# A change to a kernel

A Trainium2 kernel in Tile for eight cores. Each change is traced through the code before it is run; then its result is given, and at the end why.

## The inputs

From the reference program:

~~~python
kernel_name = 'mk_seq_preln_d1_jaxref_r8_ea5418'
~~~

The reference program's inputs, by name, type and shape, before any split over the cores:

~~~text
L0_attn_x: bfloat16 [2, 1024, 256]
L0_attn_W_K: bfloat16 [16, 128, 256]
L0_attn_W_Q: bfloat16 [16, 128, 256]
L0_attn_W_V: bfloat16 [16, 128, 256]
L0_attn_W_O: bfloat16 [256, 2048]
L0_ffn_router_weight: bfloat16 [32, 256]
L0_ffn_e_score_correction_bias: bfloat16 [32]
L0_ffn_gate_proj: bfloat16 [32, 128, 256]
L0_ffn_up_proj: bfloat16 [32, 128, 256]
L0_ffn_down_proj: bfloat16 [32, 256, 128]
L0_ffn_shared_gate: bfloat16 [256, 256]
L0_ffn_shared_up: bfloat16 [256, 256]
L0_ffn_shared_down: bfloat16 [256, 256]
~~~

## The kernel

This version passes the check below. Lines that stand in the diff are not repeated here, as marked.

~~~python
# ... lines 1 to 15 stand in the diff
    nc = tc.nc
    x = ins["L0_attn_x"].rearrange("b t d -> (b t) d")
    out = outs[0].rearrange("b t d -> (b t) d")
    wq = ins["L0_attn_W_Q"].rearrange("h i d -> (h i) d")
    wk = ins["L0_attn_W_K"].rearrange("h i d -> (h i) d")
    wv = ins["L0_attn_W_V"].rearrange("h i d -> (h i) d")
    wo = ins["L0_attn_W_O"]
    rw = ins["L0_ffn_router_weight"]
    rb = ins["L0_ffn_e_score_correction_bias"]
    wg = ins["L0_ffn_gate_proj"].rearrange("e i d -> (e i) d")
# ... lines 26 to 45 stand in the diff
            return t
# ... lines 47 to 337 stand in the diff
~~~

## The check

Each version is built for the chip and then run in the instruction-level simulator with its race detector on. The run must end, and the outputs must be finite and agree with the reference within bounds. A version can fail by a data race, a semaphore race, a deadlock, NaN or inf, wrong values, a read of memory that it has not written, or a refusal by the build. The simulator fills memory that was never written with NaN and refuses most reads of bytes that still belong to an earlier tile. Tile gives a tile its slot at its first write; tiles of one tag take their slots in the order in which the code first writes them, while other ready work may be reordered; a deadlock over slots is found when the kernel is built. The race detector takes semaphore waits and drains, with what follows from them, as order. Queue order serves between TensorE's matmuls and transposes, except in the row-tile case below; on another engine it does not order a compute instruction's write after an earlier compute instruction's read, whatever the distance. It also counts as data races, when nothing orders them, two engines on one PSUM bank and 32-partition quadrant, reads included; two matmuls from different row tiles of one tiling mode into one bank and quadrant; and two Pool instructions in which different Q7 cores both read or both write the same 16 partitions, the cores being counted from each operand's start partition. A wait on an engine's compute instruction covers its earlier compute instructions. Most reads of SBUF or PSUM bytes last written under another tensor's name are refused, padding included.

## Change 1, to the kernel above

~~~diff
--- before.py
+++ after.py
@@ -1,15 +1,17 @@
 import concourse.bass as bass
 from concourse import mybir
 from concourse.masks import make_identity
+from contextlib import ExitStack
 BF = mybir.dt.bfloat16
 F32 = mybir.dt.float32
 FH = mybir.dt.float16
-SHIFT = -3.0
 ALU = mybir.AluOpType
 ACTF = mybir.ActivationFunctionType
 AX = mybir.AxisListType
+ENG = mybir.EngineType
 RG = [list(range(8))]
 SCALE = 128 ** -0.5
+SHIFT = -3.0
 def input_shard_spec():
     return {}
 def kernel(tc, ins, outs):
@@ -26,20 +28,22 @@
     wu = ins["L0_ffn_up_proj"].rearrange("e i d -> (e i) d")
     wd = ins["L0_ffn_down_proj"].rearrange("e h i -> (e h) i")
     sg, su, sd = ins["L0_ffn_shared_gate"], ins["L0_ffn_shared_up"], ins["L0_ffn_shared_down"]
+    V, A, G, PE = nc.vector, nc.scalar, nc.gpsimd, nc.tensor
     pid = nc.sync.partition_id()
-    gpid = nc.gpsimd.partition_id()
-    from contextlib import ExitStack
     with ExitStack() as ctx:
         cp = ctx.enter_context(tc.sbuf_pool(name="cp", bufs=1))
-        wk2 = ctx.enter_context(tc.sbuf_pool(name="wk2", bufs=2))
+        w2 = ctx.enter_context(tc.sbuf_pool(name="w2", bufs=2))
+        hp = ctx.enter_context(tc.sbuf_pool(name="hp", bufs=4))
         dr = ctx.enter_context(tc.tile_pool(name="dr", bufs=1, space=bass.MemoryType.DRAM))
-        pm = ctx.enter_context(tc.psum_pool(name="pm", bufs=2))
+        pS = ctx.enter_context(tc.psum_pool(name="pS", bufs=3))
+        pZ = ctx.enter_context(tc.psum_pool(name="pZ", bufs=3))
+        pM = ctx.enter_context(tc.psum_pool(name="pM", bufs=2))
+        ctx.enter_context(tc.manual_schedule(engines={ENG.PE, ENG.Activation, ENG.DVE, ENG.Pool, ENG.SP}))
         xs = []
         for c in range(4):
             t = cp.tile([128, 4, 256], BF, name=f"x{c}")
-            nc.scalar.dma_start(out=t[:], in_=x[c * 512:(c + 1) * 512, :].rearrange("(j p) d -> p j d", p=128))
+            A.dma_start(out=t[:], in_=x[c * 512:(c + 1) * 512, :].rearrange("(j p) d -> p j d", p=128))
             xs.append(t)
-        wT = {}
         def loadT(name, src, rows, cols):
             t = cp.tile([128, cols // 128, rows], BF, name=name)
             nc.sync.dma_start_transpose(out=t[:], in_=src)
@@ -47,291 +51,392 @@
         wqT = loadT("wqT", wq[bass.ds(pid * 256, 256), :], 256, 256)
         wkT = loadT("wkT", wk[bass.ds(pid * 256, 256), :], 256, 256)
         wvT = loadT("wvT", wv[bass.ds(pid * 256, 256), :], 256, 256)
+        woT = loadT("woT", wo[:, bass.ds(pid * 256, 256)], 256, 256)
         mine = cp.tile([128, 3072], BF, name="mine")
         nc.sync.dma_start_transpose(out=mine[:, 0:1024].rearrange("p (a r) -> p a r", a=2), in_=wg[bass.ds(pid * 512, 512), :])
         nc.sync.dma_start_transpose(out=mine[:, 1024:2048].rearrange("p (a r) -> p a r", a=2), in_=wu[bass.ds(pid * 512, 512), :])
         nc.sync.dma_start_transpose(out=mine[:, 2048:3072].rearrange("p (a r) -> p a r", a=1), in_=wd[bass.ds(pid * 1024, 1024), :])
-        woT = loadT("woT", wo[:, bass.ds(pid * 256, 256)], 256, 256)
-        rwT = loadT("rwT", rw[:, :], 32, 256)
-        sgT = loadT("sgT", sg[:, :], 256, 256)
-        suT = loadT("suT", su[:, :], 256, 256)
-        sdT = loadT("sdT", sd[:, :], 256, 256)
         xo = cp.tile([128, 2, 256], BF, name="xo")
         xv = x.rearrange("(T cc rp) d -> cc rp T d", T=2, cc=2)
         for cc in range(2):
-            nc.gpsimd.dma_start(out=xo[cc * 64:(cc + 1) * 64, :, :], in_=xv[cc][bass.ds(gpid * 64, 64), :, :])
+            nc.sync.dma_start(out=xo[cc * 64:(cc + 1) * 64, :, :], in_=xv[cc][bass.ds(pid * 64, 64), :, :])
         bias = cp.tile([128, 32], BF, name="bias")
-        nc.gpsimd.dma_start(out=bias[:], in_=rb.rearrange("(o e) -> o e", o=1).broadcast_to([128, 32]))
+        nc.sync.dma_start(out=bias[:], in_=rb.rearrange("(o e) -> o e", o=1).broadcast_to([128, 32]))
+        shn = []
+        for nm, src in (("sgn", sg), ("sun", su), ("sdn", sd)):
+            t = cp.tile([128, 2, 256], BF, name=nm)
+            A.dma_start(out=t[:], in_=src.rearrange("(a p) d -> p a d", p=128))
+            shn.append(t)
+        rwn = cp.tile([32, 256], BF, name="rwn")
+        A.dma_start(out=rwn[:], in_=rw[:, :])
+        identh = cp.tile([128, 128], FH, name="identh")
+        make_identity(nc, identh[:])
+        mhalf = cp.tile([128, 4], F32, name="mhalf")
+        G.memset(mhalf[:], -0.5)
+        shift = cp.tile([128, 1], F32, name="shift")
+        G.memset(shift[:], SHIFT)
         ident = cp.tile([128, 128], BF, name="ident")
         make_identity(nc, ident[:])
-        identh = cp.tile([128, 128], FH, name="identh")
-        make_identity(nc, identh[:])
-        identf = cp.tile([128, 128], F32, name="identf")
-        make_identity(nc, identf[:])
-        shift = cp.tile([128, 1], F32, name="shift")
-        nc.gpsimd.memset(shift[:], SHIFT)
-        mhalf = cp.tile([128, 4], F32, name="mhalf")
-        nc.gpsimd.memset(mhalf[:], -0.5)
         vx = []
         for c in range(4):
             t = cp.tile([128, 4, 2, 129], FH, name=f"vx{c}")
-            nc.gpsimd.memset(t[:, :, :, 128:129], 1.0)
+            G.memset(t[:, :, :, 128:129], 1.0)
             vx.append(t)
-        gall = cp.tile([128, 8, 3072], BF, name="gall")
-        with tc.collective(replica_groups=RG, shared_outs=[gall[:]], sems=1, stream="w") as cc_:
-            (recv,) = cc_.sems
-            inc = cc_.remote_dma_broadcast_einops(gall[:], mine[:], remote_sem=recv, repeat="R p f -> S p R f")
-            cc_.wait_inc(recv, inc, acquire=[gall[:]])
-        xT, qT, kT = [], [], []
-        def ln_chunk(c, ps):
-            st = wk2.tile([128, 4, 6], F32, name="st")
-            mv = wk2.tile([128, 4, 2], F32, name="mv")
-            ve = wk2.tile([128, 4], F32, name="ve")
-            rs = wk2.tile([128, 4], F32, name="rs")
-            xn = wk2.tile([128, 4, 256], FH, name="xn")
+        identf = cp.tile([128, 128], F32, name="identf")
+        tri = cp.tile([128, 8, 8], F32, name="tri")
+        rwf = cp.tile([128, 2, 32], F32, name="rwf")
+        biasf = cp.tile([128, 32], F32, name="biasf")
+        rall = cp.tile([128, 32], F32, name="rall")
+        def late_consts():
+            make_identity(nc, identf[:])
+            G.memset(tri[:], 1.0)
+            G.affine_select(out=tri[:], in_=tri[:], compare_op=ALU.is_gt, fill=0.0, base=0,
+                            pattern=[[1, 8], [-1, 8]], channel_multiplier=0)
+            G.tensor_copy(biasf[:], bias[:])
+        xT = [cp.tile([128, 2, 512], FH, name=f"xT{c}") for c in range(4)]
+        qT = [cp.tile([128, 2, 512], FH, name=f"qT{c}") for c in range(4)]
+        kT = [cp.tile([128, 2, 512], FH, name=f"kT{c}") for c in range(4)]
+        lnst = {}
+        def ln_stats(c):
+            st = w2.tile([128, 4, 6], F32, name="st")
+            mv = w2.tile([128, 4, 2], F32, name="mv")
+            ve = w2.tile([128, 4], F32, name="ve")
+            rs = w2.tile([128, 4], F32, name="rs")
             for j in range(4):
-                nc.vector.bn_stats(out=st[:, j, :], in_=xs[c][:, j, :])
+                V.bn_stats(out=st[:, j, :], in_=xs[c][:, j, :])
             for j in range(4):
-                nc.vector.bn_aggr(out=mv[:, j, :], in_=st[:, j, :])
-            nc.vector.tensor_scalar_add(ve[:], mv[:, :, 1], 1e-5)
-            nc.gpsimd.tensor_tensor(out=rs[:], in0=ve[:], in1=mhalf[:], op=ALU.pow)
+                V.bn_aggr(out=mv[:, j, :], in_=st[:, j, :])
+            V.tensor_scalar_add(ve[:], mv[:, :, 1], 1e-5)
+            G.tensor_tensor(out=rs[:], in0=ve[:], in1=mhalf[:], op=ALU.pow)
+            lnst[c] = (mv, rs)
+        def ln_apply(c):
+            mv, rs = lnst[c]
+            xn = w2.tile([128, 4, 256], FH, name="xn")
             for j in range(4):
-                nc.vector.tensor_scalar(out=xn[:, j, :], in0=xs[c][:, j, :], scalar1=mv[:, j, 0:1], scalar2=rs[:, j:j + 1],
-                                        op0=ALU.subtract, op1=ALU.mult)
-            t = cp.tile([128, 2, 512], FH, name=f"xT{c}")
-            p = pm.tile([128, 2, 512], FH, name="m")
+                V.tensor_scalar(out=xn[:, j, :], in0=xs[c][:, j, :], scalar1=mv[:, j, 0:1], scalar2=rs[:, j:j + 1],
+                                op0=ALU.subtract, op1=ALU.mult)
+            p = pM.tile([128, 2, 512], FH, name="m")
             for j in range(4):
                 for kb in range(2):
-                    nc.tensor.transpose(p[:, kb, j * 128:(j + 1) * 128], xn[:, j, kb * 128:(kb + 1) * 128], identh[:])
-            nc.vector.tensor_copy(t[:], p[:])
-            xT.append(t)
-        def qkv_chunk(c, ps):
-            for w, lst, nm, eng in ((wqT, qT, "q", "a"), (wkT, kT, "k", "v")):
-                p = ps.tile([128, 2, 512], F32, name="S")
+                    PE.transpose(p[:, kb, j * 128:(j + 1) * 128], xn[:, j, kb * 128:(kb + 1) * 128], identh[:])
+            V.tensor_copy(xT[c][:], p[:])
+        def qkv_unit(c, u):
+            p = pS.tile([128, 512], F32, name="S")
+            if u < 4:
+                w, dst = ((wqT, qT), (wkT, kT))[u // 2]
+                h = u % 2
+                for kb in range(2):
+                    PE.matmul(p[:], lhsT=w[:, kb, h * 128:(h + 1) * 128], rhs=xT[c][:, kb, :], start=kb == 0, stop=kb == 1)
+                A.copy(dst[c][:, h, :], p[:])
+            else:
+                for jj in range(2):
+                    j = (u - 4) * 2 + jj
+                    for kb in range(2):
+                        PE.matmul(p[:, jj * 256:(jj + 1) * 256], lhsT=xT[c][:, kb, j * 128:(j + 1) * 128], rhs=wvT[:, kb, :],
+                                  start=kb == 0, stop=kb == 1)
+                V.tensor_copy(vx[c][:, (u - 4) * 2:(u - 3) * 2, :, 0:128], p[:].rearrange("p (j h e) -> p j h e", j=2, h=2))
+        shT = []
+        def shared_T(i):
+            p = pM.tile([128, 2, 256], BF, name="m")
+            for a in range(2):
+                for kb in range(2):
+                    PE.transpose(p[:, kb, a * 128:(a + 1) * 128], shn[i][:, a, kb * 128:(kb + 1) * 128], ident[:])
+            t = cp.tile([128, 2, 256], BF, name=f"shT{i}")
+            A.copy(t[:], p[:])
+            shT.append(t)
+        def router_T():
+            p = pM.tile([128, 2, 32], BF, name="m")
+            for kb in range(2):
+                PE.transpose(p[:, kb, :], rwn[:, kb * 128:(kb + 1) * 128], ident[0:32, 0:32])
+            A.copy(rwf[:], p[:])
+        def s_step(c, h, u):
+            s = pS.tile([128, 512], F32, name="S")
+            e = hp.tile([128, 512], FH, name="P")
+            P = []
+            off = 0
+            if u < 0:
+                kbs = [(c - 1, u + 4)]
+            else:
+                kbs = [(c, 0)] if u == 0 else [(c, 1)] if u == 1 else [(c, 2), (c, 3)]
+            for kc, kb in kbs:
+                q0 = kb if kc == c else 0
+                n = 512 - q0 * 128
+                PE.matmul(s[:, off:off + n], lhsT=kT[kc][:, h, kb * 128:(kb + 1) * 128], rhs=qT[c][:, h, q0 * 128:],
+                          start=True, stop=True)
+                P.append((e, off, kc, kb, q0))
+                off += n
+            A.activation(out=e[:, 0:off], in_=s[:, 0:off], func=ACTF.Exp, scale=SCALE, bias=shift[:])
+            if u == 2:
+                dv = e[:, 0:512].rearrange("p (a b) -> p a b", a=2)[:, :, 0:128]
+                G.affine_select(out=dv, in_=dv, compare_op=ALU.is_ge, fill=0.0, base=0,
+                                pattern=[[0, 2], [1, 128]], channel_multiplier=-1)
+            elif u >= 0:
+                dv = e[:, 0:128]
+                G.affine_select(out=dv, in_=dv, compare_op=ALU.is_ge, fill=0.0, base=0,
+                                pattern=[[1, 128]], channel_multiplier=-1)
+            return P
+        zst = {}
+        def av_step(c, h, P):
+            for e, off, kc, kb, q0 in P:
+                for qt in range(q0, 4):
+                    b = qt // 2
+                    first = (c, h, b) not in zst
+                    if first:
+                        zst[(c, h, b)] = pZ.tile([128, 2, 129], F32, name="z")
+                    z = zst[(c, h, b)]
+                    PE.matmul(z[:, qt % 2, :], lhsT=e[:, off + (qt - q0) * 128:off + (qt - q0 + 1) * 128],
+                              rhs=vx[kc][:, kb, h, :], start=first, stop=(kc == c and kb == qt), skip_group_check=True)
+        zsb = {}
+        def z_evac(c, h, b):
+            z = zst.pop((c, h, b))
+            i = (c * 2 + h) * 4 + b * 2
+            r = rall[:, i:i + 2].unsqueeze(2)
+            V.reciprocal(r, z[:, :, 128:129])
+            zs = w2.tile([128, 2, 128], FH, name=f"zs{b}")
+            V.tensor_tensor(out=zs[:], in0=z[:, :, 0:128], in1=r.to_broadcast([128, 2, 128]), op=ALU.mult)
+            zsb[(c, h, b)] = zs
+        zTs = {}
+        def z_tr(c, h):
+            p = pM.tile([128, 512], FH, name="m")
+            for qt in range(4):
+                PE.transpose(p[:, qt * 128:(qt + 1) * 128], zsb[(c, h, qt // 2)][:, qt % 2, :], identh[:])
+            zT = w2.tile([128, 512], FH, name=f"zT{h}")
+            V.tensor_copy(zT[:], p[:])
+            zTs[(c, h)] = zT
+        parts = [cp.tile([128, 4, 256], FH, name=f"part{c}") for c in range(4)]
+        def oproj(c, hf):
+            p = pS.tile([128, 512], F32, name="S")
+            for q in range(2):
+                qt = hf * 2 + q
                 for h in range(2):
-                    for kb in range(2):
-                        nc.tensor.matmul(p[:, h, :], lhsT=w[:, kb, h * 128:(h + 1) * 128], rhs=xT[c][:, kb, :],
-                                         start=kb == 0, stop=kb == 1)
-                t = cp.tile([128, 2, 512], FH, name=f"{nm}T{c}")
-                if eng == "a":
-                    nc.scalar.copy(t[:], p[:])
-                else:
-                    nc.vector.tensor_copy(t[:], p[:])
-                lst.append(t)
-            p = ps.tile([128, 4, 256], F32, name="S")
-            for j in range(4):
-                for kb in range(2):
-                    nc.tensor.matmul(p[:, j, :], lhsT=xT[c][:, kb, j * 128:(j + 1) * 128], rhs=wvT[:, kb, :],
-                                     start=kb == 0, stop=kb == 1)
-            nc.vector.tensor_copy(vx[c][:, :, :, 0:128], p[:].rearrange("p j (h e) -> p j h e", h=2))
-        def attn_chunk(c, ps, pz, pp):
-            zTs = []
-            for h in range(2):
-                P = []
-                if c % 2:
-                    for pr in range(2):
-                        s = ps.tile([128, 2, 512], F32, name="S")
-                        for i in range(2):
-                            kb = pr * 2 + i
-                            nc.tensor.matmul(s[:, i, :], lhsT=kT[c - 1][:, h, kb * 128:(kb + 1) * 128], rhs=qT[c][:, h, :],
-                                             start=True, stop=True)
-                        e = pp.tile([128, 1024], FH, name=f"P{pr}")
-                        nc.scalar.activation(out=e[:], in_=s[:].rearrange("p a b -> p (a b)"), func=ACTF.Exp, scale=SCALE, bias=shift[:])
-                        P += [(e, 0, c - 1, pr * 2, 0), (e, 512, c - 1, pr * 2 + 1, 0)]
-                for pr in range(2):
-                    s = ps.tile([128, 1024], F32, name="S")
-                    off = 0
-                    e = pp.tile([128, 1024], FH, name=f"D{pr}")
-                    for i in range(2):
-                        kb = pr * 2 + i
-                        n = 512 - kb * 128
-                        nc.tensor.matmul(s[:, off:off + n], lhsT=kT[c][:, h, kb * 128:(kb + 1) * 128], rhs=qT[c][:, h, kb * 128:],
-                                         start=True, stop=True)
-                        P.append((e, off, c, kb, kb))
-                        off += n
-                    nc.scalar.activation(out=e[:, 0:off], in_=s[:, 0:off], func=ACTF.Exp, scale=SCALE, bias=shift[:])
-                    step = 512 - pr * 256
-                    dv = e[:, 0:2 * step].rearrange("p (a b) -> p a b", a=2)[:, :, 0:128]
-                    nc.gpsimd.affine_select(out=dv, in_=dv, compare_op=ALU.is_ge, fill=0.0, base=0,
-                                            pattern=[[0, 2], [1, 128]], channel_multiplier=-1)
-                z = pz.tile([128, 2, 512], F32, name="z")
-                seen = set()
-                for n, (e, off, kc, kb, q0) in enumerate(P):
-                    for qt in range(q0, 4):
-                        b = qt // 2
-                        o = (qt % 2) * 129
-                        nc.tensor.matmul(z[:, b, o:o + 129], lhsT=e[:, off + (qt - q0) * 128:off + (qt - q0 + 1) * 128],
-                                         rhs=vx[kc][:, kb, h, :], start=b not in seen, stop=(kc == c and kb == qt),
-                                         skip_group_check=True)
-                        seen.add(b)
-                zv = z[:, :, 0:258].rearrange("p b (q e) -> p b q e", q=2)
-                r = wk2.tile([128, 2, 2, 1], F32, name="r")
-                nc.vector.reciprocal(r[:], zv[:, :, :, 128:129])
-                zs = wk2.tile([128, 4, 128], FH, name="zs")
-                nc.vector.tensor_tensor(out=zs[:].rearrange("p (b q) e -> p b q e", b=2), in0=zv[:, :, :, 0:128],
-                                        in1=r[:].to_broadcast([128, 2, 2, 128]), op=ALU.mult)
-                p = pm.tile([128, 512], FH, name="m")
-                for qt in range(4):
-                    nc.tensor.transpose(p[:, qt * 128:(qt + 1) * 128], zs[:, qt, :], identh[:])
-                zT = wk2.tile([128, 512], FH, name=f"zT{h}")
-                nc.vector.tensor_copy(zT[:], p[:])
-                zTs.append(zT)
-            p = ps.tile([128, 4, 256], F32, name="S")
-            for qt in range(4):
-                for h in range(2):
-                    nc.tensor.matmul(p[:, qt, :], lhsT=zTs[h][:].rearrange("p (a f) -> p f a", f=4)[:, qt, :], rhs=woT[:, h, :],
-                                     start=h == 0, stop=h == 1)
-            part = cp.tile([128, 4, 256], FH, name=f"part{c}")
-            nc.vector.tensor_copy(part[:], p[:])
-            return part
+                    PE.matmul(p[:, q * 256:(q + 1) * 256], lhsT=zTs[(c, h)][:].rearrange("p (a f) -> p f a", f=4)[:, qt, :],
+                              rhs=woT[:, h, :], start=h == 0, stop=h == 1)
+            V.tensor_copy(parts[c][:, hf * 2:hf * 2 + 2, :].rearrange("p a b -> p (a b)"), p[:])
         res = [cp.tile([128, 256], FH, name=f"res{T}") for T in range(2)]
-        def reduce_chunk(c, part):
+        def reduce_chunk(c):
+            part = parts[c]
             dst = res[c // 2][(c % 2) * 64:(c % 2) * 64 + 64, :]
-            with tc.collective(replica_groups=RG, shared_outs=[dst], shared_ins=[part[:]], sems=1) as cc_:
+            with tc.collective(replica_groups=RG, shared_outs=[dst], shared_ins=[part[:]], sems=1, stream=f"r{c}") as cc_:
                 (recv,) = cc_.sems
                 inc = cc_.remote_dma_broadcast_einops(dst, part[:], remote_sem=recv, reduce="R (S t) j d -> S (t j) d",
                                                       op=ALU.add)
                 cc_.wait_inc(recv, inc, acquire=[dst], acquire_for_writing=[part[:]])
-        rwf = cp.tile([128, 2, 32], F32, name="rwf")
-        nc.gpsimd.tensor_copy(rwf[:], rwT[:])
-        biasf = cp.tile([128, 32], F32, name="biasf")
-        nc.gpsimd.tensor_copy(biasf[:], bias[:])
-        def route(T):
+        info = [{}, {}]
+        def route_a(T):
             x1 = cp.tile([128, 256], F32, name=f"x1_{T}")
-            nc.vector.tensor_tensor(out=x1[:], in0=res[T][:], in1=xo[:, T, :], op=ALU.add)
-            st = wk2.tile([128, 6], F32, name="st2")
-            mv = wk2.tile([128, 2], F32, name="mv2")
-            ve = wk2.tile([128, 1], F32, name="ve2")
-            rs = wk2.tile([128, 1], F32, name="rs2")
-            nc.vector.bn_stats(out=st[:], in_=x1[:])
-            nc.vector.bn_aggr(out=mv[:], in_=st[:])
-            nc.vector.tensor_scalar_add(ve[:], mv[:, 1:2], 1e-5)
-            nc.gpsimd.tensor_tensor(out=rs[:], in0=ve[:], in1=mhalf[:, 0:1], op=ALU.pow)
-            xn = wk2.tile([128, 256], F32, name="xn2")
-            nc.vector.tensor_scalar(out=xn[:], in0=x1[:], scalar1=mv[:, 0:1], scalar2=rs[:], op0=ALU.subtract, op1=ALU.mult)
-            p = pm.tile([128, 2, 128], F32, name="m")
+            V.tensor_tensor(out=x1[:], in0=res[T][:], in1=xo[:, T, :], op=ALU.add)
+            st = w2.tile([128, 6], F32, name="st2")
+            mv = w2.tile([128, 2], F32, name="mv2")
+            ve = w2.tile([128, 1], F32, name="ve2")
+            rs = w2.tile([128, 1], F32, name="rs2")
+            V.bn_stats(out=st[:], in_=x1[:])
+            V.bn_aggr(out=mv[:], in_=st[:])
+            V.tensor_scalar_add(ve[:], mv[:, 1:2], 1e-5)
+            G.tensor_tensor(out=rs[:], in0=ve[:], in1=mhalf[:, 0:1], op=ALU.pow)
+            xn = w2.tile([128, 256], F32, name="xn2")
+            V.tensor_scalar(out=xn[:], in0=x1[:], scalar1=mv[:, 0:1], scalar2=rs[:], op0=ALU.subtract, op1=ALU.mult)
+            info[T].update(x1=x1, xn=xn)
+        def route_b(T):
+            xn = info[T]["xn"]
+            p = pM.tile([128, 2, 128], F32, name="m")
             for kb in range(2):
-                nc.tensor.transpose(p[:, kb, :], xn[:, kb * 128:(kb + 1) * 128], identf[:])
-            xnf = wk2.tile([128, 2, 128], F32, name="xnf")
+                PE.transpose(p[:, kb, :], xn[:, kb * 128:(kb + 1) * 128], identf[:])
+            xnf = w2.tile([128, 2, 128], F32, name="xnf")
             xnb = cp.tile([128, 2, 128], BF, name=f"xnb{T}")
-            nc.vector.tensor_copy(xnb[:], p[:])
-            nc.vector.tensor_copy(xnf[:], p[:])
-            lg = pm.tile([128, 32], F32, name="m")
+            V.tensor_copy(xnf[:], p[:])
+            V.tensor_copy(xnb[:], p[:])
+            info[T].update(xnf=xnf, xnb=xnb)
+        def route_c(T):
+            xnf = info[T]["xnf"]
+            lg = pM.tile([128, 32], F32, name="m")
             for kb in range(2):
-                nc.tensor.matmul(lg[:], lhsT=xnf[:, kb, :], rhs=rwf[:, kb, :], start=kb == 0, stop=kb == 1)
-            en = wk2.tile([128, 32], F32, name="en")
-            nc.scalar.activation(out=en[:], in_=lg[:], func=ACTF.Exp, scale=-1.0)
-            V = nc.vector
-            den = wk2.tile([128, 32], F32, name="den")
+                PE.matmul(lg[:], lhsT=xnf[:, kb, :], rhs=rwf[:, kb, :], start=kb == 0, stop=kb == 1)
+            en = w2.tile([128, 32], F32, name="en")
+            A.activation(out=en[:], in_=lg[:], func=ACTF.Exp, scale=-1.0)
+            info[T].update(en=en)
+        def route_d(T):
+            en = info[T]["en"]
+            den = w2.tile([128, 32], F32, name="den")
             V.tensor_scalar_add(den[:], en[:], 1.0)
-            sc = wk2.tile([128, 32], F32, name="sc")
+            sc = w2.tile([128, 32], F32, name="sc")
             V.reciprocal(sc[:], den[:])
-            sb = wk2.tile([128, 32], F32, name="sb")
+            sb = w2.tile([128, 32], F32, name="sb")
             V.tensor_tensor(out=sb[:], in0=sc[:], in1=biasf[:], op=ALU.add)
             s4 = sb[:].rearrange("p (g a b) -> p g a b", g=8, a=2)
-            mx = wk2.tile([128, 8, 2], F32, name="mx")
-            sm = wk2.tile([128, 8, 2], F32, name="sm")
+            mx = w2.tile([128, 8, 2], F32, name="mx")
+            sm = w2.tile([128, 8, 2], F32, name="sm")
             V.tensor_tensor(out=mx[:], in0=s4[:, :, :, 0], in1=s4[:, :, :, 1], op=ALU.max)
             V.tensor_tensor(out=sm[:], in0=s4[:, :, :, 0], in1=s4[:, :, :, 1], op=ALU.add)
-            g1 = wk2.tile([128, 8], F32, name="g1")
-            g2 = wk2.tile([128, 8], F32, name="g2")
-            gs = wk2.tile([128, 8], F32, name="gs")
+            g1 = w2.tile([128, 8], F32, name="g1")
+            g2 = w2.tile([128, 8], F32, name="g2")
+            gs = w2.tile([128, 8], F32, name="gs")
             V.tensor_tensor(out=g1[:], in0=mx[:, :, 0], in1=mx[:, :, 1], op=ALU.add)
             V.tensor_tensor(out=g2[:], in0=sm[:, :, 0], in1=sm[:, :, 1], op=ALU.max)
             V.tensor_tensor(out=gs[:], in0=g1[:], in1=g2[:], op=ALU.max)
-            ga = wk2.tile([128, 8, 8], F32, name="ga")
-            gb = wk2.tile([128, 8, 8], F32, name="gb")
+            ga = w2.tile([128, 8, 8], F32, name="ga")
+            gb = w2.tile([128, 8, 8], F32, name="gb")
             gi = gs[:].unsqueeze(2).to_broadcast([128, 8, 8])
             gj = gs[:].unsqueeze(1).to_broadcast([128, 8, 8])
             V.tensor_tensor(out=ga[:], in0=gj, in1=gi, op=ALU.is_gt)
             V.tensor_tensor(out=gb[:], in0=gj, in1=gi, op=ALU.is_equal)
             V.tensor_tensor(out=gb[:], in0=gb[:], in1=tri[:], op=ALU.mult)
             V.tensor_tensor(out=ga[:], in0=ga[:], in1=gb[:], op=ALU.add)
-            rk = wk2.tile([128, 8], F32, name="rk")
+            rk = w2.tile([128, 8], F32, name="rk")
             V.tensor_reduce(out=rk[:], in_=ga[:], axis=AX.X, op=ALU.add)
-            gm = wk2.tile([128, 8], F32, name="gm")
+            gm = w2.tile([128, 8], F32, name="gm")
             V.tensor_scalar(out=gm[:], in0=rk[:], scalar1=3.5, scalar2=None, op0=ALU.is_lt)
-            ms = wk2.tile([128, 8, 4], F32, name="ms")
+            ms = w2.tile([128, 8, 4], F32, name="ms")
             V.tensor_tensor(out=ms[:], in0=sb[:].rearrange("p (g e) -> p g e", g=8),
                             in1=gm[:].unsqueeze(2).to_broadcast([128, 8, 4]), op=ALU.mult)
             msf = ms[:].rearrange("p g e -> p (g e)")
             V.tensor_scalar_add(msf, msf, 0.0)
-            m8 = wk2.tile([128, 8], F32, name="m8")
+            m8 = w2.tile([128, 8], F32, name="m8")
             V.max(out=m8[:], in_=msf)
-            mr = wk2.tile([128, 32], F32, name="mr")
+            mr = w2.tile([128, 32], F32, name="mr")
             V.match_replace(out=mr[:], in_to_replace=m8[:], in_values=msf, imm_value=-3e38)
-            w = wk2.tile([128, 32], F32, name="w")
+            w = w2.tile([128, 32], F32, name="w")
             V.tensor_scalar(out=w[:], in0=mr[:], scalar1=-2e38, scalar2=None, op0=ALU.is_lt)
             V.tensor_tensor(out=w[:], in0=w[:], in1=sc[:], op=ALU.mult)
-            ws = wk2.tile([128, 1], F32, name="ws")
+            ws = w2.tile([128, 1], F32, name="ws")
             V.tensor_reduce(out=ws[:], in_=w[:], axis=AX.X, op=ALU.add)
             V.tensor_scalar_add(ws[:], ws[:], 1e-20)
             V.reciprocal(ws[:], ws[:])
-            cb = wk2.tile([128, 32], BF, name="cb")
+            cb = w2.tile([128, 32], BF, name="cb")
             V.tensor_scalar(out=cb[:], in0=w[:], scalar1=ws[:], scalar2=2.5, op0=ALU.mult, op1=ALU.mult)
-            pt = pm.tile([32, 128], BF, name="m")
-            nc.tensor.transpose(pt[:], cb[:], ident[:])
-            ct = wk2.tile([32, 128], BF, name="ct")
+            info[T].update(cb=cb)
+        def route_e(T):
+            pt = pM.tile([32, 128], BF, name="m")
+            PE.transpose(pt[:], info[T]["cb"][:], ident[:])
+            ct = w2.tile([32, 128], BF, name="ct")
             V.tensor_copy(ct[:], pt[:])
             cd = dr.tile([1, 4096], BF, name=f"cd{T}")
             nc.sync.dma_start(out=cd[:].rearrange("o (e t) -> (o e) t", e=32), in_=ct[:])
             cB = cp.tile([128, 32, 128], BF, name=f"cB{T}")
             nc.sync.dma_start(out=cB[:].rearrange("p e t -> p (e t)"), in_=cd[:].broadcast_to([128, 4096]))
-            return x1, xnb, cB
-        tri = cp.tile([128, 8, 8], F32, name="tri")
-        nc.gpsimd.memset(tri[:], 1.0)
-        nc.gpsimd.affine_select(out=tri[:], in_=tri[:], compare_op=ALU.is_gt, fill=0.0, base=0,
-                                pattern=[[1, 8], [-1, 8]], channel_multiplier=0)
-        with tc.psum_pool(name="ps", bufs=2) as ps, tc.psum_pool(name="pz", bufs=1) as pz, tc.sbuf_pool(name="pp", bufs=2) as pp:
-            info = [None, None]
-            for b in range(2):
-                for c in (2 * b, 2 * b + 1):
-                    ln_chunk(c, ps)
-                    qkv_chunk(c, ps)
-                for c in (2 * b, 2 * b + 1):
-                    part = attn_chunk(c, ps, pz, pp)
-                    reduce_chunk(c, part)
-                if b == 0:
-                    info[0] = route(0)
-        with tc.psum_pool(name="pf", bufs=2, reuse_waits="tile") as pf, tc.sbuf_pool(name="hp", bufs=3) as hp:
-            for T in range(2):
-                if T == 1:
-                    info[1] = route(1)
-                x1, xnb, cB = info[T]
-                y = pf.tile([128, 256], F32, name="y")
-                steps = [(None, 2)] + [(R, 4) for R in range(8)]
-                for si, (R, ne) in enumerate(steps):
-                    g = pf.tile([128, 512], F32, name="g")
-                    u = pf.tile([128, 512], F32, name="u")
-                    n = ne * 128
-                    for e in range(ne):
-                        for kb in range(2):
-                            lw = sgT[:, kb, e * 128:(e + 1) * 128] if R is None else gall[:, R, kb * 512 + e * 128:kb * 512 + (e + 1) * 128]
-                            nc.tensor.matmul(g[:, e * 128:(e + 1) * 128], lhsT=lw, rhs=xnb[:, kb, :], start=kb == 0, stop=kb == 1)
-                    for e in range(ne):
-                        for kb in range(2):
-                            lw = suT[:, kb, e * 128:(e + 1) * 128] if R is None else gall[:, R, 1024 + kb * 512 + e * 128:1024 + kb * 512 + (e + 1) * 128]
-                            nc.tensor.matmul(u[:, e * 128:(e + 1) * 128], lhsT=lw, rhs=xnb[:, kb, :], start=kb == 0, stop=kb == 1)
-                    s = hp.tile([128, 512], BF, name="s")
-                    nc.scalar.activation(out=s[:, 0:n], in_=g[:, 0:n], func=ACTF.Silu)
-                    hh = hp.tile([128, 512], BF, name="hh")
-                    nc.vector.tensor_tensor(out=hh[:, 0:n], in0=s[:, 0:n], in1=u[:, 0:n], op=ALU.mult)
-                    if R is not None:
-                        hc = hp.tile([128, 512], BF, name="hc")
-                        nc.vector.tensor_tensor(out=hc[:], in0=hh[:], in1=cB[:, R * 4:(R + 1) * 4, :].rearrange("p e t -> p (e t)"), op=ALU.mult)
-                        hh = hc
-                    for e in range(ne):
-                        rhs = sdT[:, e, :] if R is None else gall[:, R, 2048 + e * 256:2048 + (e + 1) * 256]
-                        nc.tensor.matmul(y[:], lhsT=hh[:, e * 128:(e + 1) * 128], rhs=rhs,
-                                         start=si == 0 and e == 0, stop=si == 8 and e == 3)
-                o = wk2.tile([128, 256], BF, name="o")
-                nc.vector.tensor_tensor(out=o[:], in0=y[:], in1=x1[:], op=ALU.add)
-                oall = cp.tile([128, 8, 256], BF, name=f"oall{T}")
-                with tc.collective(replica_groups=RG, shared_outs=[oall[:]], sems=1) as cc_:
-                    (recv,) = cc_.sems
-                    inc = cc_.remote_dma_broadcast_einops(oall[:], o[:], remote_sem=recv, repeat="R p f -> S p R f")
-                    cc_.wait_inc(recv, inc, acquire=[oall[:]])
-                ov = out.rearrange("(T cc R p) d -> T cc p R d", T=2, cc=2, R=8)
-                for cc in range(2):
-                    eng = nc.sync if cc == 0 else nc.scalar
-                    eng.dma_start(out=ov[T, cc], in_=oall[cc * 64:(cc + 1) * 64, :, :])
+            info[T].update(cB=cB)
+        ylive = {}
+        def gu_step(T, R):
+            ne = 2 if R is None else 4
+            n = ne * 128
+            xnb = info[T]["xnb"]
+            g = pS.tile([128, 512], F32, name="S")
+            u = pZ.tile([128, 512], F32, name="z")
+            for dst, si, base in ((g, 0, 0), (u, 1, 1024)):
+                for e in range(ne):
+                    for kb in range(2):
+                        lw = shT[si][:, kb, e * 128:(e + 1) * 128] if R is None else \
+                            gall[:, R, base + kb * 512 + e * 128:base + kb * 512 + (e + 1) * 128]
+                        PE.matmul(dst[:, e * 128:(e + 1) * 128], lhsT=lw, rhs=xnb[:, kb, :], start=kb == 0, stop=kb == 1)
+            s = hp.tile([128, 512], BF, name="s")
+            A.activation(out=s[:, 0:n], in_=g[:, 0:n], func=ACTF.Silu)
+            hh = hp.tile([128, 512], BF, name="hh")
+            V.tensor_tensor(out=hh[:, 0:n], in0=s[:, 0:n], in1=u[:, 0:n], op=ALU.mult)
+            if R is not None:
+                hc = hp.tile([128, 512], BF, name="hc")
+                V.tensor_tensor(out=hc[:], in0=hh[:], in1=info[T]["cB"][:, R * 4:(R + 1) * 4, :].rearrange("p e t -> p (e t)"), op=ALU.mult)
+                hh = hc
+            return hh
+        def down_step(T, R, hh, first, last):
+            ne = 2 if R is None else 4
+            if first:
+                ylive[T] = pZ.tile([128, 256], F32, name="z")
+            y = ylive[T]
+            for e in range(ne):
+                rhs = shT[2][:, e, :] if R is None else gall[:, R, 2048 + e * 256:2048 + (e + 1) * 256]
+                PE.matmul(y[:], lhsT=hh[:, e * 128:(e + 1) * 128], rhs=rhs, start=first and e == 0, stop=last and e == ne - 1)
+        def finish(T):
+            o = w2.tile([128, 256], BF, name="o")
+            V.tensor_tensor(out=o[:], in0=ylive[T][:], in1=info[T]["x1"][:], op=ALU.add)
+            oall = cp.tile([128, 8, 256], BF, name=f"oall{T}")
+            with tc.collective(replica_groups=RG, shared_outs=[oall[:]], sems=1, stream=f"o{T}") as cc_:
+                (recv,) = cc_.sems
+                inc = cc_.remote_dma_broadcast_einops(oall[:], o[:], remote_sem=recv, repeat="R p f -> S p R f")
+                cc_.wait_inc(recv, inc, acquire=[oall[:]])
+            ov = out.rearrange("(T cc R p) d -> T cc p R d", T=2, cc=2, R=8)
+            for cc in range(2):
+                eng = nc.sync if cc == 0 else A
+                eng.dma_start(out=ov[T, cc], in_=oall[cc * 64:(cc + 1) * 64, :, :])
+        ln_stats(0)
+        ln_apply(0)
+        ln_stats(1)
+        ln_apply(1)
+        for u in (0, 2, 1, 3, 4, 5):
+            qkv_unit(0, u)
+        for i in range(3):
+            shared_T(i)
+        router_T()
+        gall = cp.tile([128, 8, 3072], BF, name="gall")
+        with tc.collective(replica_groups=RG, shared_outs=[gall[:]], sems=1, stream="w") as cc_:
+            (recv,) = cc_.sems
+            inc = cc_.remote_dma_broadcast_einops(gall[:], mine[:], remote_sem=recv, repeat="R p f -> S p R f")
+            cc_.wait_inc(recv, inc, acquire=[gall[:]])
+        late_consts()
+        steps = []
+        for c in range(4):
+            for h in range(2):
+                for u in ([-4, -3, -2, -1] if c % 2 else []) + [0, 1, 2]:
+                    steps.append((c, h, u))
+        first_of = {c: min(i for i, s in enumerate(steps) if s[0] == c) for c in range(4)}
+        due = {}
+        def at(i, fn):
+            due.setdefault(i, []).append(fn)
+        order = (0, 2, 1, 3, 4, 5)
+        for n, u in enumerate(order):
+            at(n, lambda u=u: qkv_unit(1, u))
+        at(first_of[1] + 0, lambda: ln_stats(2))
+        at(first_of[1] + 2, lambda: ln_apply(2))
+        for n, u in enumerate(order):
+            at(first_of[1] + 4 + n, lambda u=u: qkv_unit(2, u))
+        at(first_of[1] + 8, lambda: ln_stats(3))
+        at(first_of[1] + 11, lambda: ln_apply(3))
+        for n, u in enumerate(order):
+            at(first_of[2] + n, lambda u=u: qkv_unit(3, u))
+        f3 = first_of[3]
+        at(f3 + 2, lambda: route_a(0))
+        at(f3 + 4, lambda: route_b(0))
+        at(f3 + 5, lambda: route_c(0))
+        at(f3 + 6, lambda: route_d(0))
+        at(f3 + 8, lambda: route_e(0))
+        for c in range(4):
+            for h in range(2):
+                last = max(i for i, s in enumerate(steps) if s[:2] == (c, h))
+                at(last + 1, lambda c=c, h=h: z_evac(c, h, 0))
+                at(last + 2, lambda c=c, h=h: z_evac(c, h, 1))
+                at(last + 4, lambda c=c, h=h: z_tr(c, h))
+                if h == 1:
+                    at(last + 5, lambda c=c: oproj(c, 0))
+                    at(last + 6, lambda c=c: oproj(c, 1))
+                    at(last + 8, lambda c=c: reduce_chunk(c))
+        n = len(steps)
+        ffn = []
+        for T in range(2):
+            for R in [None] + list(range(8)):
+                ffn.append((T, R))
+        LOOK = 2
+        Ps, hhs = {}, {}
+        total = n + 2
+        i = 0
+        nf = len(ffn)
+        f0 = n - 0
+        at(f0 + 4, lambda: route_a(1))
+        at(f0 + 5, lambda: route_b(1))
+        at(f0 + 6, lambda: route_c(1))
+        at(f0 + 6, lambda: route_d(1))
+        at(f0 + 8, lambda: route_e(1))
+        for i in range(max(n + 2, f0 + nf + LOOK)):
+            if i < n:
+                Ps[i] = s_step(*steps[i])
+            j = i - f0
+            if 0 <= j < nf:
+                hhs[j] = gu_step(*ffn[j])
+            if 0 <= i - 2 < n:
+                c, h, u = steps[i - 2]
+                av_step(c, h, Ps.pop(i - 2))
+            if 0 <= j - LOOK < nf:
+                T, R = ffn[j - LOOK]
+                down_step(T, R, hhs.pop(j - LOOK), R is None, R == 7)
+                if R == 7:
+                    finish(T)
+            for fn in due.pop(i, []):
+                fn()
+        assert not due, due
~~~

### Trace

1. Hunks in order.
   - Header: `ExitStack` and `ENG` are added and `SHIFT` moves.
   - Pools: `wk2` becomes `w2`; `hp` (4), `pS` (3), `pZ` (3) and `pM` (2) are added; `tc.manual_schedule` covers five engines.
   - Loads: `woT` moves earlier. `xo` and `bias` move to the sync queue with `pid`. Shared weights and the router load plainly as `shn` and `rwn`.
   - Constants: `identf`, `tri` and `biasf` are written in `late_consts`.
   - LN and QKV: split into `ln_stats`, `ln_apply` and `qkv_unit`, on tags "m" and "S". TensorE transposes make `shT` and `rwf`.
   - Attention: `s_step`, `av_step`, `z_evac`, `z_tr`, `oproj`, on tags "S", "P", "z", "m".
   - Reduce: one stream per chunk into halves of `res`.
   - Router: `route_a` to `route_e`. FFN: `gu_step`, `down_step`, `finish`.
   - Driver: `steps`, `due`, `at` and one loop.

2. PSUM space. "S" is 512 fp32, one bank, three slots. "z" is at most 512 fp32 (`u`), three slots. "m" is at most 2 x 512 fp16 = 2048 bytes, two slots. The sum is 8 banks, which is exactly what a partition has.

3. Step numbering. c0 has h0 at 0-2 and h1 at 3-5. c1 has 6-12 and 13-19. c2 has 20-22 and 23-25. c3 has 26-32 and 33-39. So `n` = 40, `f0` = 40, `f3` = 26, and the loop runs i = 0 to 59.

4. Is `z_evac(c, h, 0)` at last+1 too early, since `av_step` trails by two? At i = last+1 the av step is last-1, which is u = 1. The remaining u = 2 has `kbs` 2 and 3 with q0 = 2 and 3, so it touches only b = 1. Bank b = 0 is complete. `z_evac(c, h, 1)` at last+2 runs after `av_step` of last, because the `due` calls end the iteration.

5. The accumulation flags in "z". Only the first matmul of a (c, h, b) has `start`. The second column group starts without it, in columns 129-257 of the same bank, whose bits that first matmul cleared. The Trainium skill's page on PSUM says such a matmul overwrites where the bit is clear, and the columns are disjoint. The values hold.

6. Can "z" slots deadlock under a fixed order? For c0 h0, z0 and z1 take two slots. At i = 5 h1 takes the third, and its second tile takes the one freed by the evacuation traced at i = 3. At i = 40 the FFN's `u` takes the third slot beside (3,1,0) and (3,1,1); the latter two are evacuated at 40 and 41. At 42 `u` and then `y` are opened, with one slot left for the next `u`. At 51 the second `y` opens after `finish(0)` at 50. Each release is traced before the write that needs it.

7. Other tags. "P" has at most three tiles alive of four: made at i, read by `av_step` at i+2. `hh` and `hc` likewise. `zs0` of c0 h1 is written at i = 6 while that of h0 is read at 6 by `z_tr`; two slots serve. "S" and "m" tiles are each copied out in the function that fills them.

8. QKV order. `qkv_unit(1, ·)` runs at 0-5 and chunk 1 starts at 6. `ln_apply(2)` at 8 precedes `qkv_unit(2, ·)` at 10-15; chunk 2 starts at 20. `ln_apply(3)` at 17 precedes units at 20-25; chunk 3 starts at 26. All writers come first.

9. Transposed weights. `shn[i][:, a, kb*128:...]` holds 128 rows by 128 columns, and its transpose lands at `p[:, kb, a*128:...]`, the layout of the old `loadT`. `rwn` uses `ident[0:32, 0:32]` and gives [128, 32] per kb. `late_consts` is called before the loop, so `tri`, `biasf` and `identf` precede `route_b`. `rall` index i runs 0 to 30 by 2, inside 32 columns.

10. First reduced tile. `reduce_chunk(0)` is at 5+8 = 13 and `reduce_chunk(1)` at 19+8 = 27. `route_a(0)` is at `f3 + 2` = 28. Both halves of `res[0]` have a writer before the read.

11. Second reduced tile: does `route_a(1)` also follow both writers? `reduce_chunk(2)` is at 25+8 = 33 and writes `res[1]` partitions 0-63. For c3 h1, last = 39, so `at(last + 5, ...)` puts `oproj(3, 0)` at 44, `oproj(3, 1)` at 45, and `at(last + 8, lambda c=c: reduce_chunk(c))` puts `reduce_chunk(3)` at 47. But `at(f0 + 4, lambda: route_a(1))` is at 44. Its first instruction is `V.tensor_tensor(out=x1[:], in0=res[T][:], in1=xo[:, T, :], op=ALU.add)`, over all 128 partitions.

12. Could a dependency still put the reduce first? Tile derives dependencies from accesses traced so far. At i = 44 the only write to `res[1]` is that of chunk 2, so no edge leads from chunk 3's collective to this add. The later collective instead becomes a write after that read. Part of its source is not even computed: `parts[3]`'s second half is written by `oproj(3, 1)` at 45. The Vector order follows the code, so on each core the add precedes the local announcement that peers may write.

13. What lies in `res[1]` partitions 64-127 then? `res1` comes from `cp` with one buffer and its own name, so no earlier tile used those bytes and nothing in the printed code fills them. The add reads 64 partitions x 256 fp16 values never written, which are NaN in the simulator. If taken as plain values, NaN would spread to `x1`, the LN statistics and the output.

14. Remaining places. `route_b(1)` at 45, `route_c(1)` and `route_d(1)` at 46, and `route_e(1)` at 48 follow their own inputs, and `gu_step(1, None)` at 49 has `xnb`. `gall` is acquired before the loop and first read at 41. SBUF: `gall` 48 KiB, `cB` 16 KiB, `xT`/`qT`/`kT` 24 KiB and the rest sum below 208 KiB.

15. Weighing. Slots, banks, flags and operands close, so the build should go through. The certain fault is the read of `res[1]` three iterations before its second half's only writer. It occurs on every schedule and is met at the read itself, ahead of any NaN in an output. The forecast is a read of memory never written, with NaN as the nearest alternative report.

Verdict before the run: it reads memory that it has not written, or goes out of bounds (chance of passing: 4 in 100).

### Result

The version read memory that it had not written, or went out of bounds.

~~~text
concourse.bass_interp.WorkerFailure: Worker process crashed during simulation: 2 (exit code 1), 3 (exit code 1), 4 (exit code 1), 6 (exit code 1)
Worker 2 raised RuntimeError: Attempt to read data for sbuf tensor res1_195 (id: 51) accessed memory that's partially uninitialized
(The other workers' errors are in this exception's `raised`, and on stderr.)
~~~

## Trying a fix

Step 11 found this fault: the message's sbuf tensor `res1_195` is `res[1]`, read whole by `route_a(1)` at 44 before `reduce_chunk(3)` at 47 fills partitions 64-127. The router must follow that reduce, yet deliver `xnb` before 49 and `cB` before 50.

~~~diff
--- before.py
+++ after.py
@@ -419,9 +419,9 @@
         nf = len(ffn)
         f0 = n - 0
-        at(f0 + 4, lambda: route_a(1))
-        at(f0 + 5, lambda: route_b(1))
-        at(f0 + 6, lambda: route_c(1))
-        at(f0 + 6, lambda: route_d(1))
-        at(f0 + 8, lambda: route_e(1))
+        at(f0 + 7, lambda: route_a(1))
+        at(f0 + 8, lambda: route_b(1))
+        at(f0 + 8, lambda: route_c(1))
+        at(f0 + 8, lambda: route_d(1))
+        at(f0 + 9, lambda: route_e(1))
         for i in range(max(n + 2, f0 + nf + LOOK)):
             if i < n:
~~~

At 47 `reduce_chunk(3)` is registered first, so `route_a(1)` follows it and waits for its data. `xnb` exists at 48, before `gu_step(1, None)` at 49; `cB` is traced at the end of 49, before `gu_step(1, 0)` at 50. No tile count or space changes, and the "z" order stays. The remaining risk is a fault hidden behind the first, such as a race in the rewritten code. Chance of passing: 82 in 100.

The patched version passed the check.

The run confirms that the read of `res[1]` was the fault and that none was hidden behind it; the patched version was not run on a chip. The patch cures it. It gives up the spread of the router over 44 to 48: `route_b(1)`, `route_c(1)` and `route_d(1)` now share 48. By the code, `reduce_chunk(3)` could instead move to 45, right after `oproj(3, 1)`, with `route_a(1)` at 46 and `route_b(1)` no earlier than that, traced after it; this was not run.

## Why change 1 failed

The deciding rule comes from the tools: of this core's reads and writes of an acquired buffer, only those issued after `wait_inc` wait for the count. At 44 chunk 3's collective has not been issued, so nothing holds the add.

A chip would be harmed: the add would take whatever those 64 partitions held, and the reduced chunk 3 would never enter the result. The earlier kernel called `route(1)` after every `reduce_chunk`.

The trace in hindsight. The forecast was right. Step 11 decided it.

Step 12 is false where it says "the add precedes the local announcement that peers may write". A broadcast with `reduce=` is a pull: this core fetches its slice from the eight cores' `part` tiles, and the remote count covers peers' reads of its own `part`. No peer writes `res[1]`. That no edge leads from the collective to the add still holds.

The result settles step 13's doubt, NaN or refusal: the read itself is refused. The patched version passed with pools, tags and accumulation flags untouched, which agrees with steps 2, 5 and 6.

To carry over. When calls are scheduled by computed iteration numbers, work out for each consumer of a buffer filled in parts the number of every part's writer, the last chunk included, and check that each is issued earlier. Of this core's reads and writes of an acquired buffer, a collective's acquire holds only those issued after it.
